# A change to a kernel

A Trainium2 kernel in raw Bass. Each change is traced through the code before it is run; then its result is given, and at the end why.

## The inputs

From the reference program:

~~~python
kernel_name = 'mk_adaln_d1_jaxref_r8_cb290e'
_drawn_inputs = setup_inputs
def setup_inputs(seed: int=0):
    np.random.seed(seed)
    _w = jnp.asarray
    def _L0_attn_setup():
        import jax, jax.numpy as jnp
        import numpy as np
        B, T, DM = (1, 1024, 128)
        DS, DC, EXP = (16, 4, 2)
        DI = DM * EXP
        key = jax.random.key(seed)
        ks = jax.random.split(key, 6)
        sc = lambda k, shape, s: jax.random.normal(k, shape, jnp.float32) * s
        return {'x': jax.random.normal(ks[0], (B, T, DM), jnp.float32), 'W_in': sc(ks[1], (DM, 2 * DI), 0.02), 'conv_w': sc(ks[2], (DI, 1, DC), 0.2), 'conv_b': jnp.zeros((DI,), jnp.float32), 'W_x': sc(ks[3], (DI, 2 * DS + 1), 0.02), 'A_log': jnp.log(jnp.arange(1, DS + 1, dtype=jnp.float32)), 'D': jnp.ones((DI,), jnp.float32), 'W_out': sc(ks[4], (DI, DM), 0.02)}
    _L0_attn_in = _L0_attn_setup()
    def _L0_ffn_setup():
        import jax, jax.numpy as jnp
        import numpy as np
        B, S, D = (4, 256, 128)
        E = 8
        TOPK = 2
        I = 938
        def _swiglu(x, gate_up, down):
            h = jnp.einsum('bsd,fd->bsf', x, gate_up)
            g, u = jnp.split(h, 2, axis=-1)
            return jnp.einsum('bsi,di->bsd', jax.nn.silu(g) * u, down)
        key = jax.random.key(seed)
        ks = jax.random.split(key, 6)
        scale = 1.0 / np.sqrt(D)
        return {'hidden_states': jax.random.normal(ks[0], (B, S, D), dtype=jnp.float32), 'gate_weight': jax.random.normal(ks[1], (E, D), dtype=jnp.float32) * scale, 'shared_gate_up': jax.random.normal(ks[2], (2 * I, D), dtype=jnp.float32) * scale, 'shared_down': jax.random.normal(ks[3], (D, I), dtype=jnp.float32) * (1.0 / np.sqrt(I)), 'experts_gate_up': jax.random.normal(ks[4], (E, 2 * I, D), dtype=jnp.float32) * scale, 'experts_down': jax.random.normal(ks[5], (E, D, I), dtype=jnp.float32) * (1.0 / np.sqrt(I))}
    _L0_ffn_in = _L0_ffn_setup()
    _L0_c = _w((lambda *s: np.random.randn(*s).astype(np.float32) * 0.05)(16, 128))
    _L0_wmod = _w((lambda *s: np.random.randn(*s).astype(np.float32) * 0.05)(128, 6 * 128) * 128 ** (-0.5))
    _d = {'L0_attn_x': _L0_attn_in['x'], 'L0_attn_W_in': _L0_attn_in['W_in'], 'L0_attn_conv_w': _L0_attn_in['conv_w'], 'L0_attn_conv_b': _L0_attn_in['conv_b'], 'L0_attn_W_x': _L0_attn_in['W_x'], 'L0_attn_A_log': _L0_attn_in['A_log'], 'L0_attn_D': _L0_attn_in['D'], 'L0_attn_W_out': _L0_attn_in['W_out'], 'L0_ffn_gate_weight': _L0_ffn_in['gate_weight'], 'L0_ffn_shared_gate_up': _L0_ffn_in['shared_gate_up'], 'L0_ffn_shared_down': _L0_ffn_in['shared_down'], 'L0_ffn_experts_gate_up': _L0_ffn_in['experts_gate_up'], 'L0_ffn_experts_down': _L0_ffn_in['experts_down'], 'L0_c': _L0_c, 'L0_wmod': _L0_wmod}
    _x0 = _d['L0_attn_x']
    _d['L0_attn_x'] = jax.random.normal(jax.random.fold_in(jax.random.key(seed), 1), (16, 256, 128), dtype=_x0.dtype)
    del _x0
    return _d
def setup_inputs(seed=0):
    import zlib
    import numpy as np
    out = dict(_drawn_inputs(seed))
    spreads = {'L0_attn_conv_b': (0.0, 0.1), 'L0_attn_D': (1.0, 0.2)}
    factors = {}
    for name, (base, spread) in spreads.items():
        noise = np.random.default_rng([zlib.crc32(name.encode()), seed]).standard_normal(out[name].shape)
        drawn = base * np.exp(spread * noise) if base else spread * noise
        out[name] = jnp.asarray(drawn.astype(out[name].dtype))
    for name, factor in factors.items():
        out[name] = (out[name] * factor).astype(out[name].dtype)
    return out
~~~

## The kernel

This version passes the check below. Parts that the changes do not touch are left out, as marked.

~~~python
from contextlib import ExitStack
import numpy as np
import concourse.bass as bass
from concourse import mybir
F32 = mybir.dt.float32
F32R = mybir.dt.float32r
I32 = mybir.dt.int32
U32 = mybir.dt.uint32
ALU = mybir.AluOpType
ACT = mybir.ActivationFunctionType
AX = mybir.AxisListType
P = 128
SEQS = 16
SEQ = 256
TOKENS = SEQS * SEQ
CH = TOKENS // P
G = 8
GC = CH // G
GS = SEQS // G
GT = GC * P
DI = 2 * P
NS = 16
XD = 2 * NS + 1
TAPS = 4
# ... lines 25 to 27 left out
E = 8
FF = 938
FC = 8
FL = FF - (FC - 1) * P
WC = 3 * FC * P
TILE = 512
TR = TILE // P
REGION = TOKENS + TILE
ROW = P + 2
# ... lines 37 to 39 left out
CONST = ("ident", "below7", "above7", "lvl6", "lvl5", "lvl4", "later16", "upto16", "before", "ones")
def constants():
# ... lines 42 to 47 left out
    mats = [u == t, u > t, u <= t, span(64), span(32), span(16), same & (u > t), same & (u >= t), u < t, u >= 0]
# ... lines 49 to 53 left out
    for want in (1, 0):
        cols = [np.full((P, 1), par == want) for par in (0, 1)]
        for half in LEVELS[1:]:
            for b in range(P // (2 * half)):
                cols.append((u // (2 * half) == b) & ((u // half) % 2 == want))
        roles.append(np.concatenate(cols, 1))
    expert = np.arange(E)[None, :] + 0 * u
    seg = np.tile(np.arange(GC) > 0, E)[None, :] & (u >= 0)
    many = np.arange(E)[None, :] * TILE + 0 * u
    small = np.concatenate([upto, equal, block, *roles, seg, E - expert, expert * REGION, many], 1)
    big = np.concatenate([np.broadcast_to(m, (P, P)) for m in mats], 1)
    token = (np.arange(CH)[None, :, None] * P + np.arange(P)[:, None, None]) * 2 + np.arange(2)[None, None, :]
    return (np.ascontiguousarray(big, np.float32), np.ascontiguousarray(small, np.float32),
            np.ascontiguousarray(token, np.float32))
SMALL = {}
_at = 0
for _name, _n in (("upto", BLK), ("equal", BLK), ("block", NB), ("upper", 9), ("lower", 9), ("seg", E * GC),
                  ("rev", E), ("region", E), ("many", E)):
# ... lines 72 to 78 stand in the diff
        def sb(name, shape, dt=F32):
            return ctx.enter_context(nc.sbuf_tensor(name, shape, dt))
        def sem(name):
            return ctx.enter_context(nc.semaphore(name))
        mods_dram = nc.dram_tensor("mods_dram", (SEQS, 4, P), F32, kind="Internal").ap()
        sorted_dram = nc.dram_tensor("sorted_dram", (E * REGION, ROW), F32, kind="Internal").ap()
        result_dram = nc.dram_tensor("result_dram", (2 * TOKENS, P), F32, kind="Internal").ap()
        mats = sb("mats", [P, len(CONST), P])
        M = {n: mats[:, i, :] for i, n in enumerate(CONST)}
        small = sb("small", [P, NSMALL])
        S = {n: small[:, o:o + k] for n, (o, k) in SMALL.items()}
        token2 = sb("token2", [P, CH, 2])
        w_in = sb("w_in", [P, 4, P])
        w_out = sb("w_out", [P, 2, P])
        w_x = sb("w_x", [P, 2, XD])
        cols = sb("cols", [P, 2, TAPS + 2])
        a_log = sb("a_log", [P, NS])
        a_neg = sb("a_neg", [P, NS])
# ... lines 97 to 100 left out
        sc_t = sb("sc_t", [P, SEQS])
        shift_a = sb("shift_a", [P, SEQS])
        scale_a = sb("scale_a", [P, SEQS])
# ... lines 104 to 109 left out
        X = sb("X", [P, CH, P])
# ... lines 111 to 159 left out
        plan = sb("plan", [P, 3, E], I32)
        cmp = sb("cmp", [P, E, E])
        pad = sb("pad", [P, TR, ROW])
        xh = sb("xh", [P, TILE], F32R)
        xl = sb("xl", [P, TILE], F32R)
        stage = sb("stage", [P, WC])
        w_hi = [sb(f"w_hi{i}", [P, WC], F32R) for i in range(2)]
        w_lo = [sb(f"w_lo{i}", [P, WC], F32R) for i in range(2)]
        sg = sb("sg", [P, 3, TILE])
        prod = sb("prod", [P, 3, TILE])
        ah = sb("ah", [P, 3, TILE], F32R)
        al = sb("al", [P, 3, TILE], F32R)
        y_sb = sb("y_sb", [P, TILE])
        gated = sb("gated", [P, TILE])
# ... lines 174 to 178 left out
        fin = [stage[:, k * GC * 2 * P:(k + 1) * GC * 2 * P] for k in range(3)]
        fin += [v[:].rearrange("p h t -> p (h t)") for v in (acc, xsT, sz, xs_tok, yT)]
        fin = [v.rearrange("p (j k d) -> p j k d", j=GC, k=2) for v in fin]
        PS = ctx.enter_context(nc.psum_tensor("PS", [P, 8, 512], F32))
        NARROW = {"gate": (5,), "up": (6,), "down": 7, "turn": 5}
        WIDE = {"gate": (0, 1, 2), "up": (3, 4, 5), "down": 6, "turn": 7}
        X_BANK = (0, 1, 1, 0)
        COUNTS = PS[:, 1, 0:2 * E]
        LAST_COUNTS = PS[:, 7, 0:2 * E]
        def bank(kind, where, c=0):
            b = where[kind]
# ... lines 190 to 196 stand in the diff
            cg_done levels_in pairs_in levels_exp pairs_exp pq_ready pqT_done pqT_ready cg_used pairs_ready
            m_done mT_ready mo_ready y_done y_ready o_done var_b eps_b rstd_b shift_b nx_b h2_ready h2_both h2T_done
            xh_ready xl_ready logits_done lg_ready soft_in soft_out picked_ready counts_done counts_read
            rows_ready sorted_out dve_chain raw_in split_hi split_done  piece_hi piece_done gate_done up_done silu_done prod_done
            ah_ready al_ready al_late down_done y_bank_done y_sb_ready yt_done y_out gated_free tile_in xt_done rh_ready
            rl_ready aux_read aux_moved results_out plan_ready pads_out final_added final_gated final_sum final_ready_dve final_ready_pool
            out_done gb_in""".split()
        names += [f"final_in{g}" for g in range(G)]
        s = {n: sem("s_" + n) for n in names}
        block = ctx.enter_context(nc.Block())
# ... lines 207 to 212 stand in the diff
        def tile_count(engine, e):
            return engine.value_load(plan[0:1, 0, bass.ds(e, 1)], min_val=1, max_val=MAX_TILES)
        def tiles_of(engine, e):
            tiles = tile_count(engine, e)
            first = engine.value_load(plan[0:1, 1, bass.ds(e, 1)], min_val=0, max_val=MAX_FIRST)
            return tiles, first
        @block.sync
        def _(sp):
            def load_raw(x):
                gu = a["w_gu"][bass.ds(x, 1)].rearrange("o d f -> (o d) f")
                dn = a["w_dn"][bass.ds(x, 1)].rearrange("o f d -> (o f) d")
                last = FC - 1
                sp.dma_start(stage[:, 0:FF], gu[:, 0:FF]).then_inc(s["raw_in"], 16)
                sp.dma_start(stage[:, FC * P:FC * P + FF], gu[:, FF:2 * FF]).then_inc(s["raw_in"], 16)
                sp.dma_start(stage[:, 2 * FC * P:2 * FC * P + last * P].rearrange("p (c d) -> p c d", d=P),
# ... lines 228 to 251 stand in the diff
            load_raw(0)
            sp.wait_ge(s["mods_out"], 16)
            def load_tab(g):
                sp.dma_start(tab[:], mods_dram[bass.ds(g * GS, GS), 0:3, :].unsqueeze(0).to_broadcast(
                    [P, GS, 3, P])).then_inc(s["tab_in"], 16)
            def load_tab_g(g):
                sp.dma_start(tab_g[:], mods_dram[bass.ds(g * GS, GS), 3, :].unsqueeze(0).to_broadcast(
# ... lines 259 to 261 left out
            sp.dma_start(gb_all[:], mods_dram[:, 3, :].unsqueeze(0).to_broadcast([P, SEQS, P])).then_inc(s["gb_in"], 16)
            sp.wait_ge(s["split_done"], 1)
            load_raw(1)
            with sp.Fori(1, G) as g:
                sp.wait_ge(s["tab_free"], g)
# ... lines 267 to 296 stand in the diff
            out_view = a["out"].rearrange("(c p) d -> p c d", p=P)
            for g in range(G):
                sp.dma_start(fin[g], res[:, g * GC:(g + 1) * GC]).then_inc(s[f"final_in{g}"], 16)
            for q in range(G // 2):
                sp.wait_ge(s["final_ready_dve"], q + 1)
                apart(sp)
                sp.wait_ge(s["final_ready_pool"], q + 1)
                sp.dma_start(out_view[:, q * 2 * GC:(q + 1) * 2 * GC, :], X[:, q * 2 * GC:(q + 1) * 2 * GC, :]).then_inc(
                    s["out_done"], 16)
            sp.wait_ge(s["tile_in"], 16 * (count + 1))
            apart(sp)
            sp.wait_ge(s["out_done"], 16 * G // 2)
        @block.gpsimd
        def _(pool):
            V = nc.gpsimd
            def split_hi(x, buf):
                pool.wait_ge(s["raw_in"], 16 * NRAW * (x + 1))
                apart(pool)
                V.tensor_tensor(w_hi[buf][:], stage[:], M["ones"][:, 0:1].to_broadcast([P, WC]), ALU.mult).then_inc(
                    s["split_hi"], 1)
            def split_lo(x, buf):
                pool.wait_ge(s["split_hi"], x + 1)
                V.tensor_tensor(w_lo[buf][:], stage[:], w_hi[buf][:].bitcast(F32), ALU.subtract).then_inc(
                    s["split_done"], 1)
            def split_piece(g):
                n = WC // (G - 2)
                at = bass.ds((g - 1) * n, n)
                pool.wait_ge(s["raw_in"], 16 * NRAW * 2)
# ... lines 325 to 328 left out
                V.tensor_tensor(w_lo[1][:, at], stage[:, at], w_hi[1][:, at].bitcast(F32), ALU.subtract).then_inc(
                    s["piece_done"], 1)
            def low(I, c):
                pool.wait_ge(s["ah_ready"], I * FC + c + 1)
                V.tensor_tensor(al[:, c % 3, :], prod[:, c % 3, :], ah[:, c % 3, :].bitcast(F32),
                                ALU.subtract).then_inc(s["al_late"], 1)
            def head_root(step, c0, n):
                at = slice(c0, c0 + n)
                pool.wait_ge(s["var_a"], step)
                apart(pool)
                V.tensor_scalar_add(rstd_a[:, at], mv_a[:, at, 1], EPS).then_inc(s["eps_a"], 1)
                pool.wait_ge(s["eps_a"], step)
                V.tensor_tensor(rstd_a[:, at], rstd_a[:, at], minus_half[:, at], ALU.pow).then_inc(s["rstd_a"], 1)
                pool.wait_ge(s["rstd_a"], step)
                V.tensor_tensor(shift_n[:, at], rstd_a[:, at], away_a[:, at], ALU.mult).then_inc(s["shift_a"], 1)
# ... lines 344 to 351 left out
            def expand_c(g):
                full = [P, GC, BLK, NS]
                pool.wait_ge(s["dbc_ready"], g + 1)
                V.tensor_tensor(c_exp[:], dbc[:, :, 1 + NS:XD].unsqueeze(2).to_broadcast(full),
                                S["equal"].unsqueeze(1).unsqueeze(3).to_broadcast(full), ALU.mult).then_inc(
                    s["cexp_ready"], 1)
            def pairs_by_b(g):
                for k in range(2):
                    j0, j1 = k * GC // 2, (k + 1) * GC // 2
                    pool.wait_ge(s["cg_used"], 2 * g + k + 1)
                    V.tensor_tensor(pair[:, j0:j1], pair[:, j0:j1],
                                    dB[:, j0:j1].unsqueeze(2).to_broadcast([P, GC // 2, BLK, NS]),
                                    ALU.mult).then_inc(s["pairs_ready"], 1)
            def sort_rows(g, k):
                if k == 0:
                    pool.wait_ge(s["rows_ready"], g + 1)
                    apart(pool)
                for j in range(GC):
                    pool.indirect_dma_start(
                        out=sorted_dram, out_offset=bass.IndirectOffsetOnAxis(
                            ap=slot[:, k, j:j + 1].bitcast(U32), axis=0),
                        in_=h2[:, k, j, :], in_offset=None, bounds_check=E * REGION - 1,
                        oob_is_err=False).then_inc(s["sorted_out"], 16)
            def add_shared(g):
                pool.wait_ge(s["y_out"], g + 1)
# ... lines 377 to 382 stand in the diff
            pool.wait_ge(s["setup_mem"], 1)
# ... lines 384 to 400 stand in the diff
                    sort_rows(g - 1, 0)
                    sort_rows(g - 1, 1)
                    low(g - 1, 4)
                inverse_root(g)
                if prev:
                    low(g - 1, 5)
                if head:
                    expand_c(g + 1)
                if prev:
                    low(g - 1, 6)
                    low(g - 1, 7)
                    add_shared(g - 1)
# ... lines 413 to 423 stand in the diff
            pool.wait_ge(s["plan_ready"], 1)
            def results(i):
                pool.wait_ge(s["y_out"], SHARED + 1 + i)
                apart(pool)
                for r in range(TR):
                    pool.indirect_dma_start(
                        out=result_dram, out_offset=bass.IndirectOffsetOnAxis(
                            ap=aux_d[:, r:r + 1].bitcast(U32), axis=0),
                        in_=y_rows[:, r, :], in_offset=None, bounds_check=2 * TOKENS - 1,
                        oob_is_err=False).then_inc(s["results_out"], 16)
            def expert(e, buf, more):
                tiles, first = tiles_of(pool, e)
                if more:
                    pool.wait_ge(s["y_bank_done"], SHARED + first)
                    split_hi(e + 2, 1 - buf)
                    split_lo(e + 2, 1 - buf)
                with pool.Fori(0, tiles) as t:
                    results(first + t + 1)
            results(0)
            with pool.Fori(0, E // 2 - 1) as k:
                expert(2 * k, 1, True)
# ... lines 445 to 460 left out
        def _(pe):
            def mm(out, lhsT, rhs, start=True, stop=True, **k):
                return nc.tensor.matmul(out, lhsT, rhs, start=start, stop=stop, **k)
# ... lines 464 to 520 left out
            def project_in(g, m, tailed):
# ... lines 522 to 527 left out
                mm(PS[:, X_BANK[m], :], w_in[:, m, :], hT[:]).then_inc(s["xz_done"], 1)
# ... lines 529 to 535 left out
            def turn_xs(g, first):
                if not first:
                    pe.wait_ge(s["y_ready"], 2 * g)
                for j in range(GC):
                    for h in range(2):
                        c0 = (j % 2) * DI + h * P
# ... lines 542 to 550 left out
            def sum_spans(g):
# ... lines 552 to 557 left out
                mm(PS[:, 2, 320:320 + GC * BLK], M["later16"], dl_upto[:].rearrange("p j a -> p (j a)")).then_inc(
# ... lines 559 to 592 left out
            def turn_h2(g, more):
                pe.wait_ge(s["h2_ready"], g + 1)
                if more:
# ... lines 596 to 599 left out
            def route(g):
                pe.wait_ge(s["xh_ready"], g + 1)
                pe.wait_ge(s["xl_ready"], g + 1)
                for j in range(GC):
                    o = PS[:, 1, j * E:(j + 1) * E]
                    mm(o, xl[:, j * P:(j + 1) * P], gate_hi[:], True, False)
                    mm(o, xh[:, j * P:(j + 1) * P], gate_lo[:], False, False)
                    last = mm(o, xh[:, j * P:(j + 1) * P], gate_hi[:], False, True)
                last.then_inc(s["logits_done"], 1)
            def count_picks(g, counts):
                pe.wait_ge(s["picked_ready"], g + 1)
                mm(counts[:, 0:E], M["before"], ranks[:, :, GC - 1])
                mm(counts[:, E:2 * E], M["ones"], ranks[:, :, GC - 1]).then_inc(s["counts_done"], 1)
            pe.wait_ge(s["c_in"], 32)
# ... lines 614 to 625 stand in the diff
            gather_c(0)
            def body(g, prev, head):
                if prev:
# ... lines 629 to 642 left out
                if prev:
                    count_picks(g - 1, COUNTS)
# ... lines 645 to 690 left out
            body(0, False, True)
            pe.wait_ge(s["split_done"], 1)
            apart(pe)
            with pe.Fori(1, G - 1) as g:
                body(g, True, True)
            body(G - 1, True, False)
            route(G - 1)
# ... lines 698 to 708 stand in the diff
            turn_result(G - 1, WIDE)
            def turn_tile(i):
# ... lines 711 to 717 left out
            def tile_body(buf, i):
                I = SHARED + i
                pe.wait_ge(s["rh_ready"], i + 1)
                for c in range(FC):
                    gate_up(buf, I, c, WIDE, (s["rl_ready"], i + 1) if c == 0 else None)
                    if c == 1:
                        turn_result(I - 1, WIDE)
                    if c >= 2:
                        down(buf, I, c - 2, WIDE)
                pe.wait_ge(s["y_out"], I + 1)
                turn_tile(i + 1)
                down(buf, I, FC - 2, WIDE)
                down(buf, I, FC - 1, WIDE)
            def expert(e, buf, first=None):
                if first is None:
                    tiles, first = tiles_of(pe, e)
                else:
                    tiles = tile_count(pe, e)
                pe.wait_ge(s["split_done"], e + 2)
                apart(pe)
                with pe.Fori(0, tiles) as t:
                    tile_body(buf, first + t)
                return first + tiles
            with pe.Fori(0, E // 2 - 1) as k:
                expert(2 * k + 1, 0, expert(2 * k, 1))
            count = expert(E - 1, 0, expert(E - 2, 1))
            pe.wait_ge(s["rl_ready"], count + 1)
            turn_result(SHARED + count - 1, WIDE)
        @block.scalar
        def _(act):
            A = nc.scalar
            def silu(I, c, where):
                act.wait_ge(s["gate_done"], I * FC + c + 1)
                if where is NARROW and c >= 3:
                    act.wait_ge(s["prod_done"], I * FC + c - 2)
                A.activation(sg[:, c % 3, :], bank("gate", where, c), ACT.Silu).then_inc(s["silu_done"], 1)
            def high(I, c, where):
                act.wait_ge(s["prod_done"], I * FC + c + 1)
                if where is NARROW and c >= 3:
                    act.wait_ge(s["down_done"], I * (FC - 3) + c - 2)
                A.copy(ah[:, c % 3, :], product_in(where, c)).then_inc(s["ah_ready"], 1)
            def keep_result(I, where):
                act.wait_ge(s["y_bank_done"], I + 1)
                A.copy(y_sb[:], bank("down", where)).then_inc(s["y_sb_ready"], 1)
# ... lines 762 to 768 left out
            def last_tap(g, h):
                act.wait_ge(s["xz_done"], 4 * g + h + 1)
                src = PS[:, X_BANK[h], :]
                A.copy(xcp[:, h, :, TAPS - 1:], src.rearrange("p (q t) -> p q t", q=GS))
                A.activation(acc[:, h, :], src, ACT.Identity, bias=cols[:, h, TAPS:TAPS + 1],
                             scale=cols[:, h, TAPS - 1:TAPS]).then_inc(s["tap_ready"], 1)
            def silu_z(g, h, first=False):
# ... lines 776 to 778 left out
                A.activation(sz[:, h, :], PS[:, X_BANK[2 + h], :], ACT.Silu).then_inc(s["sz_ready"], 1)
            def silu_x(g, h, first=False):
# ... lines 781 to 783 left out
                A.activation(xsT[:, h, :], acc[:, h, :], ACT.Silu).then_inc(s["xs_ready"], 1)
            def softplus(g):
                act.wait_ge(s["nabs_ready"], g + 1)
                A.activation(sp1[:], sp0[:], ACT.Exp).then_inc(s["exp1_done"], 1)
                act.wait_ge(s["exp1_done"], g + 1)
                A.activation(sp2[:], sp1[:], ACT.Ln, bias=1.0).then_inc(s["soft_ready"], 1)
            def keep_xs(g):
                for k in range(2):
                    act.wait_ge(s["xst_done"], 2 * g + k + 1)
                    A.copy(xs_tok[:, 2 * k:2 * k + 2, :].rearrange("p j d -> p (j d)"), PS[:, 3 + k, :]).then_inc(
                        s["xst_ready"], 1)
            def level_decays(g):
                act.wait_ge(s["levels_in"], g + 1)
                A.activation(lev[:], lev[:], ACT.Exp).then_inc(s["levels_exp"], 1)
            def pair_decays(g):
                for k in range(2):
                    act.wait_ge(s["pairs_in"], 2 * g + k + 1)
                    v = pair[:, 2 * k:2 * k + 2].rearrange("p j a n -> p (j a n)")
                    A.activation(v, v, ACT.Exp).then_inc(s["pairs_exp"], 1)
            def keep_factors(g):
                for k in range(2):
                    act.wait_ge(s["pqT_done"], 2 * g + k + 1)
                    A.copy(pqT[:, k].rearrange("p j t -> p (j t)"), PS[:, 3 + k, :]).then_inc(s["pqT_ready"], 1)
            def keep_next(g):
                act.wait_ge(s["m_done"], g + 1)
                A.copy(mT[:, :, 1, :], PS[:, 2, 0:GS * P].rearrange("p (q t) -> p q t", q=GS)).then_inc(
                    s["mo_ready"], 1)
            def keep_h2(g, first):
# ... lines 812 to 814 left out
                A.copy(xh[:], PS[:, 0, :]).then_inc(s["xh_ready"], 1)
            def copy_h2(g):
                act.wait_ge(s["h2_ready"], g + 1)
                A.copy(h2[:, 1, :, 0:P], h2[:, 0, :, 0:P]).then_inc(s["h2_both"], 1)
            def head_norm(g, seen):
                act.wait_ge(s["shift_a"], seen)
                for j in range(GC):
                    c = bass.ds(g * GC + j, 1)
                    last = A.activation(nx_a[:, j, :], X[:, c, :].rearrange("p o d -> p (o d)"), ACT.Identity,
                                        bias=shift_n[:, c], scale=rstd_a[:, c])
                last.then_inc(s["nx_ready"], 1)
            def tail_norm(g):
                act.wait_ge(s["shift_b"], g + 1)
                for j in range(GC):
                    c = bass.ds(g * GC + j, 1)
                    last = A.activation(nx_b[:, j, :], X[:, c, :].rearrange("p o d -> p (o d)"), ACT.Identity,
                                        bias=shift_b[:, j:j + 1], scale=rstd_b[:, j:j + 1])
                last.then_inc(s["nx_b"], 1)
            def exp_and_ln():
                A.preload_act_table_set("natural_log_exp_and_others")
# ... lines 835 to 846 stand in the diff
            silu_z(0, 1, True)
# ... lines 848 to 861 stand in the diff
                if prev:
                    silu(g - 1, 0, NARROW)
# ... lines 864 to 866 left out
                if prev:
                    silu(g - 1, 1, NARROW)
                    copy_h2(g - 1)
                    silu(g - 1, 2, NARROW)
# ... lines 871 to 876 stand in the diff
                    last_tap(g + 1, 0)
                if prev:
                    silu(g - 1, 4, NARROW)
                    high(g - 1, 1, NARROW)
                if head:
                    last_tap(g + 1, 1)
                if prev:
                    high(g - 1, 2, NARROW)
                    silu(g - 1, 5, NARROW)
                    silu(g - 1, 6, NARROW)
# ... lines 887 to 889 left out
                if prev:
                    high(g - 1, 3, NARROW)
                    high(g - 1, 4, NARROW)
# ... lines 893 to 895 left out
                if prev:
                    silu(g - 1, 7, NARROW)
                    high(g - 1, 5, NARROW)
# ... lines 899 to 902 left out
                if prev:
                    high(g - 1, 6, NARROW)
                if head:
                    keep_xs(g + 1)
                if prev:
                    high(g - 1, 7, NARROW)
# ... lines 909 to 914 left out
            body(0, False, True)
            with act.Fori(1, G - 1) as g:
# ... lines 917 to 926 stand in the diff
                act.wait_ge(s["xt_done"], i + 1)
                A.copy(xh[:], PS[:, 7, :]).then_inc(s["rh_ready"], 1)
                act.wait_ge(s["aux_moved"], i + 1)
                A.copy(aux_next[:], xin[:, :, P:P + 2]).then_inc(s["aux_read"], 1)
            def move_aux(i):
                act.wait_ge(s["results_out"], 64 * (i + 1))
                act.wait_ge(s["aux_read"], i + 2)
                A.copy(aux_w[:], aux_next[:, :, 0])
                A.copy(aux_d[:], aux_next[:, :, 1]).then_inc(s["aux_moved"], 1)
            split_tile(0)
            with act.Fori(0, E) as e:
                tiles, first = tiles_of(act, e)
                with act.Fori(0, tiles) as t:
                    i = first + t
                    silu(SHARED + i, 0, WIDE)
                    for c in range(FC):
                        if c + 1 < FC:
                            silu(SHARED + i, c + 1, WIDE)
                        high(SHARED + i, c, WIDE)
# ... lines 946 to 950 left out
        def _(dve):
# ... lines 952 to 964 left out
            def moments(src, n, stats, mv, away, done):
# ... lines 966 to 973 left out
                V.tensor_scalar_mul(away, mv[:, :, 0], -1.0).then_inc(done, 1)
            def product(I, c, where):
                dve.wait_ge(s["silu_done"], I * FC + c + 1)
                dve.wait_ge(s["up_done"], I * FC + c + 1)
                if where is NARROW and 3 <= c < CUT + 3:
                    dve.wait_ge(s["al_ready"], I * CUT + c - 2)
                elif where is NARROW and c >= CUT + 3:
                    dve.wait_ge(s["al_late"], I * (FC - CUT) + c - CUT - 2)
                V.tensor_tensor(product_in(where, c), bank("up", where, c), sg[:, c % 3, :], ALU.mult).then_inc(
                    s["prod_done"], 1)
            def low(I, c, where):
                dve.wait_ge(s["ah_ready"], I * FC + c + 1)
                V.tensor_tensor(al[:, c % 3, :], product_in(where, c), ah[:, c % 3, :].bitcast(F32),
                                ALU.subtract).then_inc(s["al_ready"], 1)
            def head_moments(c0, n):
                at = slice(c0, c0 + n)
                moments(lambda j: X[:, c0 + j, :], n, stats_a[:, at, :], mv_a[:, at, :], away_a[:, at], s["var_a"])
# ... lines 991 to 1065 left out
            def gate_y(g, h):
                dve.wait_ge(s["y_done"], 2 * g + h + 1)
                link(V.scalar_tensor_tensor(yT[:, h, :], xsT[:, h, :], cols[:, h, TAPS + 1:TAPS + 2],
                                            PS[:, 3 + h, :], ALU.mult, ALU.add))
                V.tensor_tensor(yT[:, h, :], yT[:, h, :], sz[:, h, :], ALU.mult).then_inc(s["y_ready"], 1)
            def residual(g):
# ... lines 1072 to 1074 left out
                xg = X[:, bass.ds(g * GC, GC), :]
# ... lines 1076 to 1080 left out
            def second_norm(g, first):
# ... lines 1082 to 1084 left out
                if not first:
                    dve.wait_ge(s["sorted_out"], 16 * 2 * GC * g)
                V.tensor_tensor(by_seq(h2[:, 0, :, 0:P]), by_seq(nx_b[:]), bc(tab[:, :, 1:2, :], seq),
                                ALU.add).then_inc(s["h2_ready"], 1)
# ... lines 1089 to 1094 stand in the diff
            def take_logits(g):
                dve.wait_ge(s["logits_done"], g + 1)
                V.tensor_copy(lg[:].rearrange("p j e -> p (j e)"), PS[:, 1, 0:GC * E]).then_inc(s["lg_ready"], 1)
                dve.wait_ge(s["lg_ready"], g + 1)
            ge = [P, GC, E]
            def pick(g):
                rev = bc(S["rev"].unsqueeze(1), ge)
                for k in range(2):
                    src = lg if k == 0 else r2
                    link(V.tensor_reduce(top[:, k, :], src[:], AX.X, ALU.max))
                    if k == 0:
                        V.tensor_tensor(ex[:], lg[:], bc(top[:, 0, :].unsqueeze(2), ge), ALU.subtract).then_inc(
                            s["soft_in"], 1)
                    link(V.tensor_tensor(r1[:], src[:], bc(top[:, k, :].unsqueeze(2), ge), ALU.is_equal))
                    link(V.tensor_tensor(r1[:], r1[:], rev, ALU.mult))
                    link(V.tensor_reduce(top[:, 2, :], r1[:], AX.X, ALU.max))
# ... lines 1111 to 1117 left out
            def weights(g):
                dve.wait_ge(s["soft_out"], g + 1)
                link(V.tensor_reduce(top[:, 3, :], ex[:], AX.X, ALU.add))
                V.reciprocal(top[:, 4, :], top[:, 3, :])
                link(V.tensor_tensor(r1[:], ex[:], oh[:, 1], ALU.mult))
                link(V.tensor_reduce(top[:, 5, :], r1[:], AX.X, ALU.add))
                link(V.tensor_tensor(top[:, 5, :], top[:, 5, :], top[:, 4, :], ALU.mult))
                link(V.scalar_tensor_tensor(top[:, 6, :], top[:, 4, :], 1e-8, top[:, 5, :], ALU.add, ALU.add))
                link(V.reciprocal(top[:, 7, :], top[:, 6, :]))
            def place(g, counts):
# ... lines 1128 to 1134 left out
                for k in range(2):
                    V.tensor_tensor(h2[:, k, :, P], top[:, 4 + k, :], top[:, 7, :], ALU.mult)
                    V.tensor_copy(h2[:, k, :, P + 1],
                                  token2[:, bass.ds(g * GC, GC), k:k + 1].rearrange("p j o -> p (j o)"))
                    last = V.tensor_tensor(oh[:, k], oh[:, k], ranks[:].rearrange("p e j -> p j e"), ALU.mult)
                link(last)
                link(V.tensor_reduce(top[:, 8:10, :], oh[:], AX.X, ALU.add))
                V.tensor_copy(slot[:], top[:, 8:10, :]).then_inc(s["rows_ready"], 1)
            def gate_shared(g, where):
# ... lines 1144 to 1147 left out
                V.tensor_tensor(gated[:].rearrange("p (q k d) -> p q k d", q=GS, k=2),
                                bank("turn", where).rearrange("p (q k d) -> p q k d", q=GS, k=2),
                                bc(tab_g[:].unsqueeze(2), seq), ALU.mult).then_inc(s["y_out"], 1)
                dve.wait_ge(s["y_out"], g + 1)
                apart(dve)
                V.engine_nop().then_inc(s["tab_g_free"], 1)
            dve.wait_ge(s["x_in"], 16)
# ... lines 1155 to 1162 stand in the diff
            link(V.tensor_copy(mod_rows[:, 3, :], rows[:, 3, :]))
            for k, m in enumerate((0, 3)):
                V.tensor_scalar(mod_tmp[:, k, :], mod_rows[:, m, :], 0.0, 2.0, ALU.is_ge, ALU.mult)
# ... lines 1166 to 1171 left out
            last.then_inc(s["mods_rows"], 1)
            dve.wait_ge(s["consts_in"], 16 * NCONST)
            V.tensor_copy(base[:], S["region"])
            link(V.tensor_copy(gate_hi[:], gate_w[:]))
            link(V.tensor_tensor(gate_lo[:], gate_w[:], gate_hi[:].bitcast(F32), ALU.subtract))
# ... lines 1177 to 1196 stand in the diff
                    pick(g - 1)
                sum_pairs(g)
                if prev:
                    product(g - 1, 1, NARROW)
                spread_pairs(g)
                add_pairs(g)
                if prev:
                    weights(g - 1)
                    place(g - 1, COUNTS)
                    product(g - 1, 2, NARROW)
                    low(g - 1, 0, NARROW)
# ... lines 1208 to 1224 stand in the diff
                    take_dbc(g + 1)
                if prev:
                    low(g - 1, 3, NARROW)
                if head:
                    negate_step(g + 1)
                if prev:
                    product(g - 1, 6, NARROW)
# ... lines 1232 to 1234 left out
                if prev:
                    product(g - 1, 7, NARROW)
# ... lines 1237 to 1247 left out
            body(0, False, True)
            before = chain["n"]
            with dve.Fori(1, G - 1) as g:
                chain["base"], chain["n"] = (g - 1) * PER_BODY + before, 0
                body(g, True, True)
                assert chain["n"] == PER_BODY, chain["n"]
            chain["base"], chain["n"] = (G - 2) * PER_BODY + before, 0
            body(G - 1, True, False)
# ... lines 1256 to 1263 stand in the diff
            link(V.tensor_tensor(cmp[:], bc(plan_f[:, 3, :].unsqueeze(2), [P, E, E]),
                                 bc(S["many"].unsqueeze(1), [P, E, E]), ALU.is_gt))
            link(V.tensor_reduce(plan_f[:, 0, :], cmp[:], AX.X, ALU.add))
            link(V.tensor_scalar(plan_f[:, 0, :], plan_f[:, 0, :], 1.0, None, ALU.max))
            link(V.tensor_tensor_scan(plan_f[:, 1, :], M["ones"][:, 0:E], plan_f[:, 0, :], 0.0, ALU.mult, ALU.add))
            link(V.tensor_tensor(plan_f[:, 1, :], plan_f[:, 1, :], plan_f[:, 0, :], ALU.subtract))
# ... lines 1270 to 1277 stand in the diff
                dve.wait_ge(s["rh_ready"], i + 1)
                V.tensor_tensor(xl[:], PS[:, 7, :], xh[:].bitcast(F32), ALU.subtract).then_inc(s["rl_ready"], 1)
# ... lines 1280 to 1286 left out
            with dve.Fori(0, E) as e:
                tiles, first = tiles_of(dve, e)
                with dve.Fori(0, tiles) as t:
                    i = first + t
                    product(SHARED + i, 0, WIDE)
                    for c in range(FC):
                        if c == 2:
                            give_rows(i)
                        if c + 1 < FC:
                            product(SHARED + i, c + 1, WIDE)
                        low(SHARED + i, c, WIDE)
# ... lines 1298 to 1302 left out
            for step in range(G + 2):
                if step < G:
                    dve.wait_ge(s[f"final_in{step}"], 16)
# ... lines 1306 to 1322 left out
def kernel(L0_attn_x, L0_attn_W_in, L0_attn_conv_w, L0_attn_conv_b, L0_attn_W_x, L0_attn_A_log, L0_attn_D,
# ... lines 1324 to 1328 left out
    big, small, token = constants()
# ... lines 1330 to 1352 left out
~~~

## The check

Each version is built for the chip and then run in the instruction-level simulator with its race detector on. The run must end, and the outputs must be finite and agree with the reference within bounds. A version can fail by a data race, a semaphore race, a deadlock, NaN or inf, wrong values, a read of memory that it has not written, or a refusal by the build. The simulator fills memory that was never written with NaN and refuses most reads of bytes that still belong to an earlier tile.

## Change 1, to the kernel above

~~~diff
--- before.py
+++ after.py
@@ -72,7 +72,7 @@
     SMALL[_name] = (_at, _n)
     _at += _n
 NSMALL = _at
-NCONST = 9
+NCONST = 6
 def adaln_block(nc, a):
     ctx = ExitStack()
     with ctx:
@@ -190,7 +190,7 @@
             return PS[:, b if isinstance(b, int) else b[c % len(b)], :]
         def product_in(where, c):
             return prod[:, c % 3, :] if where is NARROW else bank("up", where, c)
-        names = """passed consts_in x_in c_in setup_mem stage_clear silu_c mods_pe mods_rows mods_out a_neg_ready
+        names = """passed first_in consts_in x_in x_more c_in setup_mem stage_clear silu_c mods_pe mods_cols mods_rows mods_out a_neg_ready
             tab_in tab_free tab_g_in tab_g_free
             var_a eps_a rstd_a shift_a nx_ready nxT_done hT_ready xz_done tap_ready conv_done sz_ready xs_ready
             dbc_done dbc_ready xst_done xst_ready nabs_ready exp1_done soft_ready delta_ready cexp_ready spans_done
@@ -207,6 +207,8 @@
         def apart(engine):
             engine.sem_inc(s["passed"], 1)
         CUT = FC // 2
+        NFIRST = 3
+        EARLY = 14
         NRAW = 4
         MAX_TILES = TOKENS // TILE
         MAX_FIRST = 2 * TOKENS // TILE + E
@@ -228,24 +230,25 @@
                              dn[0:last * P, :].rearrange("(c p) d -> p c d", p=P)).then_inc(s["raw_in"], 16)
                 sp.dma_start(stage[0:FL, 2 * FC * P + last * P:WC], dn[last * P:FF, :]).then_inc(s["raw_in"], 16)
             x_view = a["x"].rearrange("(c p) d -> p c d", p=P)
-            def load_x(c0, n):
-                sp.dma_start(X[:, c0:c0 + n, :], x_view[:, c0:c0 + n, :]).then_inc(s["x_in"], 16)
+            def load_x(c0, n, done):
+                sp.dma_start(X[:, c0:c0 + n, :], x_view[:, c0:c0 + n, :]).then_inc(s[done], 16)
             def const(dst, src):
                 sp.dma_start(dst, src).then_inc(s["consts_in"], 16)
-            load_x(0, GC)
-            sp.wait_ge(s["x_in"], 16)
+            def first(dst, src):
+                sp.dma_start(dst, src).then_inc(s["first_in"], 16)
+            load_x(0, GC, "x_in")
             sp.dma_start(c_t[:], a["c_t"]).then_inc(s["c_in"], 16)
             sp.dma_start(stage[:, 0:6 * P], a["L0_wmod"]).then_inc(s["c_in"], 16)
-            const(mats[:].rearrange("p m t -> p (m t)"), a["big"])
-            const(w_in[:].rearrange("p m t -> p (m t)"), a["L0_attn_W_in"])
-            const(cols[:], a["cols"].rearrange("(h p) d -> p h d", p=P))
+            first(mats[:].rearrange("p m t -> p (m t)"), a["big"])
+            first(w_in[:].rearrange("p m t -> p (m t)"), a["L0_attn_W_in"])
+            first(cols[:], a["cols"].rearrange("(h p) d -> p h d", p=P))
+            const(w_x[:], a["L0_attn_W_x"].rearrange("(h p) d -> p h d", p=P))
+            const(a_log[:], a["a_log"].to_broadcast([P, NS]))
             const(small[:], a["small"])
             const(token2[:], a["token"])
             const(w_out[:], a["L0_attn_W_out"].rearrange("(h p) d -> p h d", p=P))
-            const(w_x[:], a["L0_attn_W_x"].rearrange("(h p) d -> p h d", p=P))
-            const(a_log[:], a["a_log"].to_broadcast([P, NS]))
             const(gate_w[:], a["gate_t"])
-            load_x(GC, CH - GC)
+            load_x(GC, CH - GC, "x_more")
             sp.wait_ge(s["mods_rows"], 1)
             sp.dma_start(mods_dram, mod_rows[:]).then_inc(s["mods_out"], 16)
             sp.wait_ge(s["stage_clear"], 1)
@@ -267,30 +270,36 @@
                 load_tab(g)
                 sp.wait_ge(s["tab_g_free"], g)
                 load_tab_g(g)
+            def pad_rows(e):
+                row = sp.value_load(plan[0:1, 2, bass.ds(e, 1)], min_val=0, max_val=(E - 1) * REGION + TOKENS)
+                sp.dma_start(sorted_dram[bass.ds(row, TILE)].rearrange("(p r) d -> p (r d)", p=P),
+                             pad[:].rearrange("p r d -> p (r d)")).then_inc(s["pads_out"], 16)
+            sp.wait_ge(s["split_done"], 2)
+            load_raw(2)
             sp.wait_ge(s["plan_ready"], 1)
             sp.wait_ge(s["setup_mem"], 2)
-            for e in range(E):
-                row = sp.value_load(plan[0:1, 2, e:e + 1], min_val=e * REGION, max_val=e * REGION + TOKENS)
-                sp.dma_start(sorted_dram[bass.ds(row, TILE)].rearrange("(p r) d -> p (r d)", p=P),
-                             pad[:].rearrange("p r d -> p (r d)")).then_inc(s["pads_out"], 16)
-            sp.wait_ge(s["pads_out"], 16 * E)
+            pad_rows(0)
             sp.wait_ge(s["sorted_out"], 16 * 2 * CH)
             def load_tile(row, i):
                 sp.wait_ge(s["aux_read"], i + 1)
                 sp.dma_start(xin[:].rearrange("p r d -> p (r d)"),
                              sorted_dram[bass.ds(row, TILE)].rearrange("(p r) d -> p (r d)", p=P)).then_inc(
                     s["tile_in"], 16)
-            def expert(e, more):
+            def expert(e):
                 tiles, first = tiles_of(sp, e)
-                if more:
-                    sp.wait_ge(s["split_done"], e + 2)
-                    load_raw(e + 2)
+                sp.wait_ge(s["pads_out"], 16 * (e + 1))
+                apart(sp)
                 with sp.Fori(0, tiles) as t:
                     load_tile(e * REGION + t * TILE, first + t)
                 return first + tiles
-            with sp.Fori(0, E - 1) as e:
-                expert(e, True)
-            count = expert(E - 1, False)
+            with sp.Fori(0, E - 2) as e:
+                expert(e)
+                pad_rows(e + 1)
+                sp.wait_ge(s["split_done"], e + 3)
+                load_raw(e + 3)
+            expert(E - 2)
+            pad_rows(E - 1)
+            count = expert(E - 1)
             load_tile(0, count)
             sp.wait_ge(s["results_out"], 64 * (count + 1))
             res = result_dram.rearrange("(c p k) d -> p c k d", p=P, k=2)
@@ -377,6 +386,9 @@
                 x = X[:, bass.ds(g * GC, GC), :].rearrange("p j d -> p (j d)")
                 V.tensor_tensor(x, x, gated[:], ALU.add).then_inc(s["gated_free"], 1)
             V.memset(minus_half[:], -0.5)
+            V.memset(stage[:, FF:FC * P], 0.0)
+            V.memset(stage[:, FC * P + FF:2 * FC * P], 0.0)
+            V.memset(stage[:, (3 * FC - 1) * P:WC], 0.0).then_inc(s["stage_clear"], 1)
             V.memset(gated[:], 0.0).then_inc(s["gated_free"], 1)
             V.memset(pad[:], 0.0).then_inc(s["setup_mem"], 1)
             V.memset(xcp[:, :, :, 0:TAPS - 1], 0.0)
@@ -384,17 +396,13 @@
             V.memset(pad[:, :, P + 1:P + 2], float(NOWHERE)).then_inc(s["setup_mem"], 1)
             pool.wait_ge(s["setup_mem"], 2)
             head_root(1, 0, GC)
-            pool.wait_ge(s["mods_pe"], 1)
-            V.memset(stage[:], 0.0).then_inc(s["stage_clear"], 1)
             pool.wait_ge(s["consts_in"], 16 * NCONST)
-            head_root(2, GC, GC)
             expand_c(0)
-            split_hi(0, 0)
-            head_root(3, 2 * GC, CH - 2 * GC)
+            head_root(2, GC, EARLY)
             def body(g, prev, head):
                 pairs_by_b(g)
                 if not prev:
-                    split_lo(0, 0)
+                    head_root(3, GC + EARLY, CH - GC - EARLY)
                 if prev and head:
                     split_piece(g)
                 if prev:
@@ -413,11 +421,11 @@
             body(0, False, True)
             with pool.Fori(1, G - 1) as g:
                 body(g, True, True)
-            body(G - 1, True, False)
             pool.wait_ge(s["piece_done"], G - 2)
             apart(pool)
             pool.sem_inc(s["split_hi"], 1)
             pool.sem_inc(s["split_done"], 1)
+            body(G - 1, True, False)
             sort_rows(G - 1, 0)
             sort_rows(G - 1, 1)
             add_shared(G - 1)
@@ -614,12 +622,12 @@
             pe.wait_ge(s["silu_c"], 1)
             mm(PS[:, 2, 0:SEQS], stage[:, 0:P], sc_t[:])
             mm(PS[:, 2, SEQS:2 * SEQS], stage[:, P:2 * P], sc_t[:])
-            mm(PS[0:SEQS, 1, :], sc_t[:], stage[:, 2 * P:6 * P]).then_inc(s["mods_pe"], 1)
-            pe.wait_ge(s["consts_in"], 16 * NCONST)
+            mm(PS[0:SEQS, 6, :], sc_t[:], stage[:, 2 * P:6 * P]).then_inc(s["mods_pe"], 1)
+            pe.wait_ge(s["first_in"], 16 * NFIRST)
             turn_x(0, True, False)
-            pe.wait_ge(s["mods_rows"], 1)
             for m in range(4):
                 project_in(0, m, False)
+            pe.wait_ge(s["consts_in"], 16 * NCONST)
             project_x(0)
             turn_xs(0, True)
             sum_spans(0)
@@ -698,11 +706,12 @@
             for c in range(FC + 2):
                 if c == 1:
                     pe.wait_ge(s["lg_ready"], G)
-                    count_picks(G - 1, LAST_COUNTS)
                 if c == 2:
                     pe.wait_ge(s["y_out"], G - 1)
                 if c < FC:
                     gate_up(0, G - 1, c, WIDE)
+                if c == 2:
+                    count_picks(G - 1, LAST_COUNTS)
                 if c >= 2:
                     down(0, G - 1, c - 2, WIDE)
             pe.wait_ge(s["counts_read"], G)
@@ -835,12 +844,15 @@
             def router_exp(g):
                 act.wait_ge(s["soft_in"], g + 1)
                 A.activation(ex[:], ex[:], ACT.Exp).then_inc(s["soft_out"], 1)
+            def split_high():
+                act.wait_ge(s["raw_in"], 16 * NRAW)
+                A.copy(w_hi[0][:], stage[:]).then_inc(s["split_hi"], 1)
             act.wait_ge(s["c_in"], 32)
             A.activation(sc_t[:], c_t[:], ACT.Silu).then_inc(s["silu_c"], 1)
-            act.wait_ge(s["consts_in"], 16 * NCONST)
             head_norm(0, 1)
-            act.wait_ge(s["mods_rows"], 1)
+            act.wait_ge(s["mods_cols"], 1)
             modulate(0)
+            act.wait_ge(s["first_in"], 16 * NFIRST)
             last_tap(0, 0)
             last_tap(0, 1)
             silu_z(0, 0, True)
@@ -848,14 +860,12 @@
             silu_x(0, 0, True)
             silu_x(0, 1, True)
             exp_and_ln()
+            act.wait_ge(s["consts_in"], 16 * NCONST)
             A.activation(a_neg[:], a_log[:], ACT.Exp).then_inc(s["a_neg_ready"], 1)
             softplus(0)
             keep_xs(0)
             level_decays(0)
             pair_decays(0)
-            def step(I, c, where):
-                silu(I, c, where)
-                high(I, c, where)
             def body(g, prev, head):
                 if head:
                     head_norm(g + 1, 3 if prev else 2)
@@ -871,6 +881,8 @@
                     router_exp(g - 1)
                     high(g - 1, 0, NARROW)
                 keep_next(g)
+                if not prev:
+                    split_high()
                 if prev:
                     silu(g - 1, 3, NARROW)
                 if head:
@@ -917,10 +929,13 @@
                 body(g, True, True)
             body(G - 1, True, False)
             copy_h2(G - 1)
+            silu(G - 1, 0, WIDE)
             for c in range(FC):
-                if c == 1:
+                if c + 1 < FC:
+                    silu(G - 1, c + 1, WIDE)
+                if c == 0:
                     router_exp(G - 1)
-                step(G - 1, c, WIDE)
+                high(G - 1, c, WIDE)
             keep_result(G - 1, WIDE)
             act.wait_ge(s["plan_ready"], 1)
             def split_tile(i):
@@ -1089,6 +1104,14 @@
                 dve.wait_ge(s["h2_ready"], g + 1)
                 apart(dve)
                 V.engine_nop().then_inc(s["tab_free"], 1)
+            def split_low(k):
+                n = WC // 3
+                at = slice(k * n, (k + 1) * n)
+                if k == 0:
+                    dve.wait_ge(s["split_hi"], 1)
+                last = V.tensor_tensor(w_lo[0][:, at], stage[:, at], w_hi[0][:, at].bitcast(F32), ALU.subtract)
+                if k == 2:
+                    last.then_inc(s["split_done"], 1)
             def low_x(g):
                 dve.wait_ge(s["xh_ready"], g + 1)
                 V.tensor_tensor(xl[:], PS[:, 0, :], xh[:].bitcast(F32), ALU.subtract).then_inc(s["xl_ready"], 1)
@@ -1155,8 +1178,8 @@
             head_moments(0, GC)
             dve.wait_ge(s["mods_pe"], 1)
             V.tensor_copy(shift_a[:], PS[:, 2, 0:SEQS])
-            V.tensor_scalar_add(scale_a[:], PS[:, 2, SEQS:2 * SEQS], 1.0)
-            rows = PS[0:SEQS, 1, :].rearrange("p (m d) -> p m d", m=4)
+            V.tensor_scalar_add(scale_a[:], PS[:, 2, SEQS:2 * SEQS], 1.0).then_inc(s["mods_cols"], 1)
+            rows = PS[0:SEQS, 6, :].rearrange("p (m d) -> p m d", m=4)
             V.tensor_copy(mod_rows[:, 1, :], rows[:, 1, :])
             V.tensor_scalar_add(mod_rows[:, 2, :], rows[:, 2, :], 1.0)
             V.tensor_copy(mod_rows[:, 0, :], rows[:, 0, :])
@@ -1177,20 +1200,21 @@
             V.memset(aux_w[:], 0.0)
             V.memset(aux_d[:], NOWHERE).then_inc(s["aux_moved"], 1)
             dve.wait_ge(s["setup_mem"], 2)
+            dve.wait_ge(s["first_in"], 16 * NFIRST)
             conv(0, 0)
             conv(0, 1)
+            dve.wait_ge(s["x_more"], 16)
+            head_moments(GC, EARLY)
             dve.wait_ge(s["a_neg_ready"], 1)
             link(V.tensor_scalar_mul(a_neg[:], a_neg[:], -1.0))
-            dve.wait_ge(s["x_in"], 32)
-            head_moments(GC, GC)
             take_dbc(0)
             negate_step(0)
             make_delta(0)
+            head_moments(GC + EARLY, CH - GC - EARLY)
             level_exponents(0)
             pair_exponents(0)
             factors(0)
             pairs_by_c(0)
-            head_moments(2 * GC, CH - 2 * GC)
             def body(g, prev, head):
                 if prev:
                     product(g - 1, 0, NARROW)
@@ -1208,17 +1232,23 @@
                 if head:
                     conv(g + 1, 0)
                 gate_y(g, 0)
+                if not prev:
+                    split_low(0)
                 if prev:
                     product(g - 1, 3, NARROW)
                     low(g - 1, 1, NARROW)
                     low(g - 1, 2, NARROW)
                 gate_y(g, 1)
+                if not prev:
+                    split_low(1)
                 if prev:
                     product(g - 1, 4, NARROW)
                 if head:
                     conv(g + 1, 1)
                 residual(g)
                 tail_moments(g)
+                if not prev:
+                    split_low(2)
                 if prev:
                     product(g - 1, 5, NARROW)
                 if head:
@@ -1256,8 +1286,8 @@
             g = G - 1
             pick(g)
             product(g, 0, WIDE)
+            weights(g)
             low(g, 0, WIDE)
-            weights(g)
             place(g, LAST_COUNTS)
             dve.wait_ge(s["counts_read"], G)
             link(V.tensor_tensor(plan_f[:, 3, :], base[:], S["region"], ALU.subtract))
@@ -1270,8 +1300,10 @@
             V.tensor_copy(plan[:, 2, :], base[:])
             V.tensor_copy(plan[:, 0:2, :], plan_f[:, 0:2, :]).then_inc(s["plan_ready"], 1)
             V.engine_nop().then_inc(s["aux_read"], 1)
+            product(g, 1, WIDE)
             for c in range(1, FC):
-                product(g, c, WIDE)
+                if c + 1 < FC:
+                    product(g, c + 1, WIDE)
                 low(g, c, WIDE)
             gate_shared(g, WIDE)
             def take_tile(i):
~~~

### Trace

1. The hunks in order.
- NCONST goes 9 to 6; new semaphores first_in, x_more and mods_cols; NFIRST=3, EARLY=14.
- sync: X loads signal x_in and x_more apart. mats, w_in and cols go to first_in; w_x, a_log, small, token2, w_out and gate_w go to consts_in.
- sync tail: load_raw(2) comes early; pad_rows is issued per expert inside the Fori.
- gpsimd: three partial memsets of stage at the start; split_hi(0)/split_lo(0) removed; head_root 2 and 3 resized; the hand-made incs of split_hi/split_done precede body(G-1).
- tensor: mods rows move from bank 1 to bank 6; the mods_rows wait is gone; the consts wait is later; count_picks(G-1) moves to c == 2.
- scalar: split_high in body(0); last shared group runs silu one ahead.
- vector: split_low in three parts, mods_cols, moments resized, last group's product runs one ahead.

2. Counts. `first(` appears 3 times: 48 = 16*NFIRST. `const(` appears 6 times: 96 = 16*NCONST. Both waits need the full sums.

3. Who reads mats, w_in or cols without a first_in wait? tensor waits before turn_x(0), scalar before last_tap, vector before conv(0, 0). gpsimd has no such wait, yet split_piece may use M["ones"] (its first operation is left out). It runs after expand_c(0), which waits dbc_ready; vector raises that in take_dbc(0), after its own first_in wait. The order is transitive.

4. X. vector waits x_in 16 for chunks 0..3 and x_more 16 before head_moments(4, 14). Chunks: 4+14+14 = 32. scalar's head_norm(1, 2) reads chunks 4..7, inside 4..17; head_norm(2, 3) needs step 3. gpsimd's head_root(3) waits var_a 3, raised by vector after make_delta(0) and before the pair work that feeds pairs_by_b(0). No cycle.

5. Are the holes of stage defined? Raw loads cover 0:938, 1024:1962 and 2048:2944 on all partitions, and 2944:3072 on partitions 0..41. The memsets cover 938:1024, 1962:2048 and 2944:3072. Together that is all 3072 columns. The wmod DMA writes 0:768, disjoint from the memsets. load_raw(0) waits mods_rows, after mods_pe and so after the matmuls that read stage, then waits stage_clear. The partial overlap at 2944 is ordered by stage_clear.

6. Bank 6 for the mods. Can tensor overwrite what vector is still reading? project_in(0, m) uses banks 0 and 1, no longer 6. NARROW up uses bank 6 first in body(1), after `pe.wait_ge(s["split_done"], 1)`, which vector raises after its row reads. Bank 2 holds the columns; its next writers printed come after modulate(0), which waits mods_cols. That increment sits on the scale_a operation, behind the shift_a copy on the same in-order engine. Closed.

7. Split of weight set 0. scalar waits raw_in 64, copies stage to w_hi[0] and raises split_hi to 1. vector waits 1 and subtracts 0:1024, 1024:2048 and 2048:3072; the last raises split_done to 1. sync then issues load_raw(1), so both readers of stage have finished. Could gpsimd's increment meet vector's split_hi wait? It follows piece_done 6, whose pieces wait raw_in 128, which exists only after split_done 1. Ordered. scalar issues split_high after keep_next(0), so mo_ready has been given before vector needs the y results; no cycle there.

8. Weight set 1. Pieces g=1..6, 512 columns each, all precede piece_done 6. body(7) has head False and splits nothing. split_done becomes 2, then load_raw(2) overwrites stage. gpsimd's split_hi(2, 0) waits raw_in 192. Before the change raw(1) already sat in stage during these bodies.

9. Raw loads in the tail: load_raw(2), then e=0..5 gives 3..8; nine in total. For e=0 sync waits split_done 3 after loading expert 0's tiles. gpsimd's expert(0) does that split after y_bank_done SHARED+0 and raw_in 192, both reachable. In a middle trip, e=3, split_done 6 comes from split 5, whose raw data was issued in trip 2. That split first waits y_bank_done SHARED+first(3), meaning the last tile of expert 2 finished; tensor's turn_tile(first(3)) precedes its last down operations and needs expert 3's first tile, which sync loads before its wait. The wait is met. Last trip e=5 waits 8 and loads 8.

10. Pads. pad_rows(0), then 1..6 in the loop, then 7. expert(e) waits 16*(e+1) with exactly e+1 issued: 16, 64 at e=3, 128 at e=7, never satisfiable by a later pad. Can a pad race with tile reads still in flight? The pad for e+1 starts at or above (e+1)*4608; tiles of e end at most at e*4608+4096. Disjoint. Upper bound: 7*4608+4096+512 = 36864 = E*REGION, legal. Scatter writes stop at the region's count, where the pad starts, and sorted_out 1024 is awaited before pads 1 to 7.

11. Last shared group on scalar: silu0, silu1, router_exp, high0, silu2, high1. Does silu1 overwrite sg[1] while product(6, 7) reads it? high(6, 7) in body(7) already waited prod_done 56. silu(c+1) later needs product(c-2), and high(c-1) before it waited prod_done for c-1.

12. vector: pick, product0, weights, low0, place, product1, then product(c+1), low(c). weights needs soft_out, which scalar gives after gate 1; tensor gives that after lg_ready 8. low0 needs high0, which waits for product0 behind silu1 and router_exp. place needs counts_done; tensor issues it after gate_up 2 and y_out 7. The head of gate_up is left out; what the tile loop prints uses the same one-ahead order of silu, high, product and low, and no printed dependence of c=2 points at place. down(0) needs low0, issued before place. No cycle.

13. Bank 7 for LAST_COUNTS: the NARROW down result of group 6 was there. y_out 7 follows the turn of that result, hence keep_result(6). Subsequent WIDE turns in bank 7 follow the counts_read wait. This is ordered.

14. Operands: scalar copies fp32 SBUF to an F32R tile, as high does into ah; vector's subtract takes two SBUF inputs starting on partition 0. gpsimd touches no PSUM in the change. split_low makes no link, so PER_BODY keeps its count.

15. Weighing. Nothing found fails. The riskiest new access is load_raw(2) and the per-expert pad DMA among tile loads; `sp.wait_ge(s["split_done"], 2)` and `sp.wait_ge(s["pads_out"], 16 * (e + 1))` close them. The remaining doubt lies in left-out bodies such as gate_up and turn_x. The forecast is a pass.

Verdict before the run: it passes the check (chance of passing: 82 in 100).

### Result

The version passed the check. It also gave the right result on a Trainium2 chip.

## Why change 1 passed

A near version failed with a data race:

~~~text
PsumBankConflict: PSUM bank conflict (core 0): DVE READ(PS) and the earlier PE WRITE(PS) both use PSUM bank 1, partitions 0-31, and nothing orders them: the earlier instruction is PE instruction #1182 and engine DVE is only synchronized with PE instructions through #1173.
Prior Instruction I-1484 :  PE Matmult out=[dt.float32@PS_set+512:[[4096, 128], [1, 512]]] in=[dt.float32r@xl_set:[[512, 128], [1, 512]], dt.float32r@w_hi0_set+128:[[3072, 128], [1, 128]]] start_tensor_calc=False stop_tensor_calc=True tile_size=(128, 128) tile_position=(0, 0)  update:S[s_gate_done]++1
[cut]
~~~

From that version to this one:

~~~diff
--- before.py
+++ after.py
@@ -705,4 +705,6 @@
             route(G - 1)
             for c in range(FC + 2):
+                if c == 1:
+                    pe.wait_ge(s["lg_ready"], G)
                 if c == 2:
                     pe.wait_ge(s["y_out"], G - 1)
@@ -710,5 +712,4 @@
                     gate_up(0, G - 1, c, WIDE)
                 if c == 2:
-                    pe.wait_ge(s["lg_ready"], G)
                     count_picks(G - 1, LAST_COUNTS)
                 if c >= 2:
~~~

In the last shared group, `route(G - 1)` leaves the router logits in PSUM bank 1, and vector's `take_logits` copies them out of `PS[:, 1, 0:GC * E]`. WIDE gate chunk 1 writes that same bank, because `"gate": (0, 1, 2)`.

Change 1 moves `count_picks` to c == 2, but leaves `pe.wait_ge(s["lg_ready"], G)` at c == 1, ahead of `gate_up(0, G - 1, 1, WIDE)`. `lg_ready` is incremented by the copy itself, so its eighth increment means that the last logits have been read. Chunk 0 uses banks 0 and 3 and needs no such wait for bank 1.

The near version put the wait at c == 2, after gate chunk 1. Its message names a PE write at `PS_set+512`, which is bank 1. The weights come from `w_hi0_set+128`, which is chunk 1, and the write updates `s_gate_done`. The DVE reader is not quoted; it is likely this `take_logits` copy. DVE was ordered with PE only through #1173, and the write is #1182.

The deciding rule is that two engines may not use one bank in one quadrant unordered. It comes from the message, and the Trainium skill's PSUM page states it too. The near version was not run on a chip.

The trace in hindsight. The forecast was right, but no step closed the bank 1 risk. Step 12 mentions `lg_ready` 8 only as a link in a deadlock check, and step 13 tests bank 7 only. The wait that keeps gate chunk 1 off the logits was never tied to bank 1.

Step 6 is false in "project_in uses banks 0 and 1, no longer 6": `X_BANK` is (0, 1, 1, 0) in both versions, and it is the mods rows that moved from bank 1 to bank 6.

Step 8 closes the early `load_raw(2)` on `piece_done` 6, and adds what held before the change. Steps 3, 6 and 12 lean on left-out lines. The simulator and chip passes settle, for this version, the doubt of step 15 about `gate_up` and `turn_x`.

To carry over. When work behind a semaphore wait is moved on the matmul queue, list every later write which that wait also holds back. Check each such write's PSUM bank against the last read by another engine, even where the two serve unrelated results.
